# A change to a kernel

A Trainium2 kernel in Tile. Each change is traced through the code before it is run; then its result is given, and at the end why.

## The kernel

This version passes the check below.

~~~python
from contextlib import ExitStack, nullcontext
import concourse.bass as bass
import concourse.tile as tile
from concourse import bass_isa, mybir
from concourse.masks import make_identity
from concourse._compat import with_exitstack
F32 = mybir.dt.float32
F8 = mybir.dt.float8e4
AF = mybir.ActivationFunctionType
ALU = mybir.AluOpType
AX = mybir.AxisListType
P = 128
HEADS = 4
HD = P // HEADS
RS = 16
STEP = RS - 2
NR = (P - RS) // STEP + 1
NT = RS * RS
RB = 4
LB = 8
NBLK = P // RB
QW = P + 2
LN_EPS = 1e-5
BN_EPS = 1e-5
ROUND = 12582912.0
N_TAPS = 25
MAX_SCORE = 64.0
GR = 16
CW = P // 2
KD = 2 * (GR + 4)
NCK = 8
def row_chunks(start, stop, n=RB):
    return [(r, min(n, stop - r)) for r in range(start, stop, n)]
@with_exitstack
def layers(
    ctx: ExitStack,
    tc: tile.TileContext,
    safe: bool,
    flag: bass.AP,
    x: bass.AP,
    ln1_g: bass.AP,
    ln1_b: bass.AP,
    w_qkv: bass.AP,
    w_out: bass.AP,
    b_out: bass.AP,
    ln2_g: bass.AP,
    ln2_b: bass.AP,
    w_p0: bass.AP,
    b_p0: bass.AP,
    dw_k: bass.AP,
    bn_g: bass.AP,
    bn_b: bass.AP,
    w_p2: bass.AP,
    b_p2: bass.AP,
    w1: bass.AP,
    w2: bass.AP,
    gamma1: bass.AP,
    beta1: bass.AP,
    gamma2: bass.AP,
    beta2: bass.AP,
    out: bass.AP,
):
    nc = tc.nc
    B = x.shape[0]
    PSUM = bass.MemoryType.PSUM
    tag = "s" if safe else "f"
    const = ctx.enter_context(tc.tile_pool(name=f"const_{tag}", bufs=1))
    dram = ctx.enter_context(
        tc.tile_pool(name=f"dram_{tag}", bufs=1, space=bass.MemoryType.DRAM)
    )
    xf_d = [dram.tile([P, P * P], F32, name=f"xf_d{b}") for b in range(B)]
    y2_d = [dram.tile([P + 4, 2, 2 * P, CW], F32, name=f"y2_d{b}") for b in range(B)]
    cv_d = [dram.tile([P // GR, 2 * P, GR * P], F32, name=f"cv_d{b}") for b in range(B)]
    dw_d = dram.tile([2 * NCK, KD, 3, 16 * 32], F32, name="dw_d")
    pad_d = dram.tile([2 * GR + 3, 7, 2 * P], F32, name="pad_d")
    band_d = dram.tile([32, 3, KD, 2 * P], F32, name="band_d")
    c1_d = [dram.tile([P, P * P], F32, name=f"c1_d{b}") for b in range(B - 1)]
    id_d = [dram.tile([P, P * P], F32, name=f"id_d{b}") for b in range(B)]
    def vector(v, name):
        n = v.shape[0] // P
        t = const.tile([P, n], F32, name=name)
        nc.sync.dma_start(out=t, in_=v.rearrange("(h p) -> p h", p=P))
        return t
    nc.scalar.preload_act_table_set("natural_log_exp_and_others")
    ident = const.tile([P, P], F32, name="ident")
    make_identity(nc, ident)
    ones = const.tile([P, HD], F32, name="ones")
    nc.vector.memset(ones, 1.0)
    eps_t = const.tile([P, 1], F32, name="eps_t")
    nc.vector.memset(eps_t, LN_EPS)
    mhalf = const.tile([P, 2], F32, name="mhalf")
    nc.vector.memset(mhalf, -0.5)
    wqkv = const.tile([P, 3 * P], F32, name="wqkv")
    nc.sync.dma_start(out=wqkv, in_=w_qkv)
    g1, b1 = vector(ln1_g, "g1"), vector(ln1_b, "b1")
    wo = const.tile([P, P], F32, name="wo")
    nc.sync.dma_start(out=wo, in_=w_out)
    bo = vector(b_out, "bo")
    g2, b2 = vector(ln2_g, "g2"), vector(ln2_b, "b2")
    wp0 = const.tile([P, 2, P], F32, name="wp0")
    nc.sync.dma_start(out=wp0, in_=w_p0.rearrange("p (h m) -> p h m", h=2))
    bp0 = vector(b_p0, "bp0")
    with (
        tc.tile_pool(name=f"prep_{tag}", bufs=1) as prep,
        tc.tile_pool(name=f"ps_p_{tag}", bufs=1, space=PSUM) as ps_p,
    ):
        center = prep.tile([P, P], F32, name="center")
        nc.vector.tensor_scalar(center, ident, -1.0 / P, None, ALU.add)
        nc.vector.tensor_scalar(wqkv[:, :P], wqkv[:, :P], float(HD) ** -0.5, None, ALU.mult)
        pb = ps_p.tile([P, 8], F32, name="pb")
        qb = const.tile([P, 1], F32, name="qb")
        nc.tensor.matmul(pb[:, 0:1], wqkv[:, :P], b1, start=True, stop=True)
        nc.vector.tensor_copy(qb, pb[:, 0:1])
        bv = prep.tile([P, 1], F32, name="bv")
        nc.tensor.matmul(pb[:, 1:2], wqkv[:, 2 * P :], b1, start=True, stop=True)
        nc.vector.tensor_copy(bv, pb[:, 1:2])
        nc.tensor.matmul(pb[:, 2:3], wo, bv, start=True, stop=True)
        nc.vector.tensor_tensor(bo, pb[:, 2:3], bo, ALU.add)
        for h in range(2):
            nc.tensor.matmul(pb[:, 3 + h : 4 + h], wp0[:, h, :], b2, start=True, stop=True)
        nc.vector.tensor_tensor(bp0, pb[:, 3:5], bp0, ALU.add)
        nc.vector.tensor_scalar(wqkv, wqkv, g1, None, ALU.mult)
        nc.vector.tensor_scalar(wp0, wp0, g2, None, ALU.mult)
        for w in (wqkv, wp0.rearrange("p h m -> p (h m)")):
            n = w.shape[1]
            pw = ps_p.tile([P, 3 * P], F32, name="pw")
            nc.tensor.matmul(pw[:, :n], center, w, start=True, stop=True)
            nc.vector.tensor_copy(w, pw[:, :n])
    quad = const.tile([P, HEADS], F32, name="quad")
    nc.vector.tensor_reduce(quad, ident.rearrange("p (q d) -> p q d", d=32), AX.X, ALU.add)
    bands = [(b, i) for b in range(B) for i in range(NR)]
    units = [(b, 0, P // GR) for b in range(B - 1)] + [(B - 1, g, P // GR // 2) for g in (0, P // GR // 2)]
    st0 = const.tile([P, NCK, 2, 4, len(units), 6], F32, name="st0")
    with ExitStack() as actx:
        pool = lambda name, bufs, **k: actx.enter_context(
            tc.tile_pool(name=f"{name}_{tag}", bufs=bufs, **k)
        )
        xp, rp, yp, op = pool("xp", 3), pool("rp", 2), pool("yp", 2), pool("op", 2)
        y2p, up, cp = pool("y2p", 1), pool("up", 3), pool("cp", 2)
        work, dev, xnp, xfp = pool("work", 1), pool("dev", 2), pool("xnp", 3), pool("xfp", 1)
        att, attn_t = pool("att", 2 if safe else 4), pool("attn_t", 2 if safe else 3)
        rowp = pool("rowp", 4, space=bass.MemoryType.DRAM)
        small, sums = pool("small", 6), pool("sums", 1)
        ps_s, ps_o, ps_m = (pool(n, k, space=PSUM) for n, k in (("ps_s", 1), ("ps_o", 1), ("ps_m", 3)))
        y2t = [[y2p.tile([P, RB, 2, CW], F32, name=f"y2_{h}{n}") for n in range(2)] for h in range(2)]
        stores = []
        xb, xr, yr, qs, kr, ob = {}, {}, {}, {}, {}, {}
        def scratch(n):
            return up.tile([P, 32 * CW], F32, name="u")[:, :n]
        def band_matrices():
            held = {}
            def zeros():
                zero = scratch(2 * 2 * 2 * CW)
                nc.gpsimd.memset(zero, 0.0)
                held["taps"] = taps = scratch(2 * P)[:N_TAPS]
                nc.sync.dma_start(out=taps, in_=dw_k.rearrange("c o i j -> (o i j) c"))
                n = (2 * GR + 3) * 7 * 2 * P // P
                nc.sync.dma_start(
                    out=pad_d.rearrange("y x c -> (y x c)").rearrange("(p n) -> p n", p=P),
                    in_=zero[:, :n],
                )
                held["zero"] = zero
            def edges(b):
                for d in (y2_d[b][0:2], y2_d[b][P + 2 :]):
                    nc.sync.dma_start(
                        out=d.rearrange("r e c x -> (r e c x)").rearrange("(p n) -> p n", p=P),
                        in_=held["zero"],
                    )
            def padded_taps():
                for dy in range(5):
                    nc.sync.dma_start(
                        out=pad_d[GR - 1 + dy, 1:6, :], in_=held["taps"][5 * dy : 5 * dy + 5, :]
                    )
            def by_outputs(ro):
                for eo in range(2):
                    nc.sync.dma_start(
                        out=band_d[2 * ro + eo].rearrange("s (r e) c -> s r (e c)", e=2),
                        in_=bass.AP(
                            pad_d.tensor,
                            pad_d[GR - 1 - ro, 1 - eo, 0:1].offset,
                            [[4 * P, 3], [7 * 2 * P, GR + 4], [1, 4 * P]],
                        ),
                    )
            def load(c, s):
                by_m = scratch(32 * 64)[:KD].rearrange("p (m c) -> p m c", m=32)
                nc.sync.dma_start(
                    out=by_m, in_=band_d[:, s, :, c : c + 64].rearrange("m p c -> p m c")
                )
                held[c, s] = by_m
            def turn(c, s):
                by_c = scratch(32 * 64)[:KD]
                copy = nc.scalar.copy if s % 2 else nc.vector.tensor_copy
                copy(by_c.rearrange("p (c m) -> p m c", m=32), held.pop((c, s)))
                nc.sync.dma_start(
                    out=dw_d[c // 16 : (c + 64) // 16, :, s, :].rearrange("k p n -> p k n"),
                    in_=by_c.rearrange("p (k n) -> p k n", n=16 * 32),
                )
            def several(*steps):
                def run_all():
                    for s in steps:
                        s()
                return run_all
            each = lambda f, args: [lambda a=a: f(*a) for a in args]
            pieces = [(c, s) for c in range(0, 2 * P, 64) for s in range(3)]
            steps = [several(zeros, *each(edges, [(b,) for b in range(B)])), padded_taps]
            for n in range(0, GR, 2):
                steps.append(several(*each(by_outputs, [(ro,) for ro in range(n, n + 2)])))
            steps += [lambda: None]
            for n in range(0, len(pieces) + 2, 2):
                steps.append(
                    several(*each(turn, pieces[max(n - 2, 0) : n]), *each(load, pieces[n : n + 2]))
                )
            return steps
        def quantised(n, w):
            q = const.tile([P, 9, P], F8, name=f"wq{n}")
            ks = const.tile([P, 1], F32, name=f"kscale{n}")
            wq.append(q)
            kscale.append(ks)
            held = {}
            def load():
                held["w"] = scratch(9 * P)
                nc.sync.dma_start(out=held["w"], in_=w)
            def largest():
                am = small.tile([P, 1], F32, name="am")
                nc.vector.tensor_reduce(am, held["w"], AX.X, ALU.max, apply_absolute_value=True)
                held["alpha"] = small.tile([P, 1], F32, name="alpha")
                nc.gpsimd.partition_all_reduce(held["alpha"], am, P, bass_isa.ReduceOp.max)
            def scales():
                alpha = held["alpha"]
                nc.vector.tensor_scalar(alpha, alpha, 1e-12, None, ALU.add)
                nc.vector.tensor_scalar(ks, alpha, 1.0 / 105.0, None, ALU.mult)
                held["ra"] = small.tile([P, 1], F32, name="ra")
                nc.vector.reciprocal(held["ra"], alpha)
            def clip():
                nc.vector.tensor_scalar(held["w"], held["w"], held["ra"], 1.0, ALU.mult, ALU.min)
            def widen():
                nc.vector.tensor_scalar(held["w"], held["w"], -1.0, 7.0, ALU.max, ALU.mult)
            def to_int():
                nc.vector.tensor_scalar(held["w"], held["w"], ROUND, None, ALU.add)
            def to_f8():
                nc.vector.tensor_scalar(
                    q.rearrange("p t o -> p (t o)"), held["w"], ROUND, None, ALU.subtract, saturate=False
                )
            def clip_all():
                scales()
                clip()
            return [load, largest, clip_all, widen, to_int, to_f8]
        def normalise(src, n):
            held = {}
            w = n // 4
            def squares():
                held["sq"] = sq = work.tile([P, LB * P], F32, name="sq")
                nc.scalar.activation(sq[:, :n], src(), AF.Square)
            def variance():
                ps = ps_m.tile([P, 2, 256], F32, name="pm")
                for m, v in enumerate((src(), held.pop("sq"))):
                    for q in range(4):
                        nc.tensor.matmul(
                            ps[32 * q : 32 * q + 32, m, :w], ones, v[:, q * w : (q + 1) * w],
                            start=True, stop=True,
                        )
                held["rstd"] = rstd = dev.tile([P, 256], F32, name="rstd")
                rstd = rstd[:, :w]
                nc.scalar.activation(rstd, ps[:, 0, :w], AF.Square, scale=1.0 / P)
                nc.vector.scalar_tensor_tensor(
                    rstd, ps[:, 1, :w], 1.0 / P, rstd, ALU.mult, ALU.subtract
                )
                nc.vector.tensor_scalar(rstd, rstd, 0.0, None, ALU.max)
            def deviation():
                rstd = held.pop("rstd")[:, :w]
                nc.scalar.activation(rstd, rstd, AF.Ln, bias=eps_t)
                nc.scalar.activation(rstd, rstd, AF.Exp, scale=-0.5)
                held["row"] = row = rowp.tile([4, 256], F32, name="row")
                nc.scalar.dma_start(out=row[:, :w], in_=rstd[0:P:32, :])
            def spread():
                row = held.pop("row")
                held["xn"] = xn = xnp.tile([P, LB * P], F32, name="xn")
                nc.sync.dma_start(
                    out=xn[:, :n].rearrange("p (q w) -> p q w", q=4),
                    in_=bass.AP(row.tensor, row.offset, [[0, P], [256, 4], [1, w]]),
                )
            def scaled():
                xn = held.pop("xn")
                halves = [xn[:, hh * n // 2 : (hh + 1) * n // 2] for hh in range(2)]
                for hh, t in enumerate(halves):
                    nc.vector.tensor_tensor(t, t, src()[:, hh * n // 2 : (hh + 1) * n // 2], ALU.mult)
                return halves
            return squares, variance, deviation, spread, scaled
        def store(out, in_):
            stores.append((out, in_))
        def flush(n):
            for out, in_ in stores[:n]:
                nc.sync.dma_start(out=out, in_=in_)
            del stores[:n]
        def rows_of(t, r, n):
            return t[:, r : r + n, :].rearrange("p r c -> p (r c)")
        def windows(a, n):
            a = a[:, : n * P]
            return bass.AP(a.tensor, a.offset, [a.ap[0], [STEP, NR], [P, n], [1, RS]])
        def load_rows(pool, name, t, r, n):
            b, i = bands[t]
            xt = pool.tile([P, LB * P], F32, name=name)
            nc.sync.dma_start(
                out=xt[:, : n * P].rearrange("p (r c) -> p r c", c=P),
                in_=x[b, :, i * STEP + r : i * STEP + r + n, :],
            )
            return xt
        def row_blocks(t):
            return row_chunks(0 if bands[t][1] == 0 else 2, RS, LB)
        def load_ahead(t, n):
            if t + 1 < len(bands):
                nxt = row_blocks(t + 1)[n]
                xb[t + 1, nxt[0]] = load_rows(xp, "xt", t + 1, *nxt)
        def ln1_begin(t):
            b, i = bands[t]
            qs[t] = yp.tile([P, RS, P], F32, name="q")
            if i:
                nc.gpsimd.tensor_copy(rows_of(qs[t], 0, 2), rows_of(qs[t - 1], RS - 2, 2))
            for held, name in ((yr, "yr"), (kr, "kr")):
                held[t] = yp.tile([P, NR, RS, RS], F32, name=name)
                if i:
                    nc.gpsimd.tensor_copy(
                        held[t][:, :, 0:2, :], held[t - 1][:, :, RS - 2 :, :]
                    )
        def ln1_chunks(t):
            chunks = []
            for at, (r, n) in enumerate(row_blocks(t)):
                held = {}
                squares, variance, deviation, spread, scaled = normalise(lambda r=r, n=n: xb[t, r][:, : n * P], n * P)
                def second(r=r, n=n, at=at, held=held, scaled=scaled):
                    held["xn"] = scaled()
                    load_ahead(t, at)
                    for hh in range(2):
                        nc.gpsimd.tensor_copy(
                            yr[t][:, :, r + hh * n // 2 : r + (hh + 1) * n // 2, :],
                            windows(held["xn"][hh], n // 2),
                        )
                def project(m, hh, r=r, n=n // 2, held=held):
                    r = r + hh * n
                    pm = ps_m.tile([P, 512], F32, name="pm")
                    nc.tensor.matmul(
                        pm[:, : n * P], wqkv[:, m * P : (m + 1) * P], held["xn"][hh],
                        start=True, stop=True,
                    )
                    if m:
                        nc.scalar.copy(kr[t][:, :, r : r + n, :], windows(pm, n))
                    else:
                        nc.scalar.activation(
                            rows_of(qs[t], r, n), pm[:, : n * P], AF.Identity, bias=qb
                        )
                chunks.append(
                    [squares, variance, deviation, spread, second]
                    + [lambda p=project, m=m, hh=hh: p(m, hh) for hh in range(2) for m in range(2)]
                )
            return chunks
        def post_begin(t):
            b, i = bands[t]
            rows = RS if i == NR - 1 else STEP
            o = ob[t]
            if i:
                nc.gpsimd.tensor_tensor(o[:, 0:2, :], o[:, 0:2, :], ob[t - 1][:, RS - 2 :, :], ALU.add)
                nc.gpsimd.tensor_scalar(o[:, 0:2, :], o[:, 0:2, :], 0.5, 1.0, ALU.mult, ALU.mult)
            seam = o[:, :rows, STEP : STEP * NR].rearrange("p r (j c) -> p r j c", c=STEP)[:, :, :, 0:2]
            nc.gpsimd.tensor_scalar(seam, seam, 0.5, 1.0, ALU.mult, ALU.mult)
        def finished(t):
            return row_chunks(0, RS if bands[t][1] == NR - 1 else STEP, LB)
        def fetch(t, n):
            xr[t, n] = load_rows(rp, "xr", t, *finished(t)[n])
        def post_chunks(t):
            b, i = bands[t]
            chunks = []
            for at, (r, n) in enumerate(finished(t)):
                held = {}
                squares, variance, deviation, spread, scaled = normalise(
                    lambda n=n, held=held: held["xf"][:, : n * P], n * P
                )
                def project(hh, r=r, n=n, at=at, held=held):
                    if hh == 0:
                        held["xf"] = xfp.tile([P, LB * P], F32, name="xf")
                    px = slice(hh * n // 2 * P, (hh + 1) * n // 2 * P)
                    pm = ps_m.tile([P, 512], F32, name="pm")
                    po = pm[:, : n // 2 * P]
                    nc.tensor.matmul(po, wo, rows_of(ob[t], r + hh * n // 2, n // 2), start=True, stop=True)
                    nc.vector.scalar_tensor_tensor(
                        held["xf"][:, px], po, bo, xr[t, at][:, px], ALU.add, ALU.add
                    )
                    if hh:
                        store(
                            xf_d[b][:, (i * STEP + r) * P : (i * STEP + r + n) * P],
                            held["xf"][:, : n * P],
                        )
                def second(held=held, scaled=scaled):
                    held["xn"] = scaled()
                def p0(h, hh, r=r, n=n // 2, held=held):
                    row = i * STEP + r + hh * n
                    pm = ps_m.tile([P, 512], F32, name="pm")
                    nc.tensor.matmul(
                        pm[:, : n * P], wp0[:, h, :], held["xn"][hh], start=True, stop=True
                    )
                    y = y2t[h].pop(0)
                    y2t[h].append(y)
                    nc.scalar.activation(
                        y[:, :n],
                        pm[:, : n * P].rearrange("p (r c e) -> p r e c", r=n, e=2),
                        AF.Identity, bias=bp0[:, h : h + 1],
                    )
                    store(
                        y2_d[b][row + 2 : row + n + 2, :, h * P : (h + 1) * P, :].rearrange(
                            "r e p x -> p (r e) x"
                        ),
                        y[:, :n].rearrange("p r e x -> p (r e) x"),
                    )
                chunks.append(
                    [lambda p=project: p(0), lambda p=project: p(1), squares, variance, deviation, spread, second]
                    + [lambda p=p0, h=h, hh=hh: p(h, hh) for hh in range(2) for h in range(2)]
                )
            return chunks
        def conv_steps(n):
            b, g0, ng = units[n]
            nc_ = 32 // ng
            tiles = [(k, jj, c) for k in range(NCK) for jj in range(2) for c in range(0, 8, nc_)]
            steps, U, W = [], {}, {}
            def load(at):
                k, jj, c = tiles[at]
                if c == 0:
                    W[k, jj] = up.tile([P, 3, 8, 32], F32, name="w")
                ut = up.tile([P, 32 * CW], F32, name="u").rearrange(
                    "p (g c x) -> p g c x", g=ng, c=nc_
                )
                U[at] = ut
                for half in range(2):
                    ch = 32 * k + 16 * half + 8 * jj + c
                    if c == 0:
                        nc.sync.dma_start(
                            out=W[k, jj][64 * half : 64 * half + KD].rearrange("p s c m -> p s (c m)"),
                            in_=dw_d[2 * k + half, :, :, 256 * jj : 256 * jj + 256],
                        )
                    for a, z in ((0, GR), (GR, GR + 4)):
                        nc.sync.dma_start(
                            out=ut[64 * half + 2 * a : 64 * half + 2 * z].rearrange(
                                "p g c x -> p g (c x)"
                            ),
                            in_=bass.AP(
                                y2_d[b].tensor,
                                y2_d[b][GR * g0 + a, 0, ch, 0:1].offset,
                                [[2 * P * CW, 2 * (z - a)], [GR * 2 * 2 * P * CW, ng], [1, nc_ * CW]],
                            ),
                        )
            def products(at):
                k, jj, c0 = tiles[at]
                ut, wt = U.pop(at), W[k, jj]
                nj = nc_ // 4
                pc = [ps_m.tile([P, nj, ng, CW], F32, name="pm") for _ in range(2)]
                for j in range(nj):
                    for s, (a, z) in ((1, (0, CW)), (0, (1, CW)), (2, (0, CW - 1))):
                        for half in range(2):
                            hs = slice(64 * half, 64 * half + KD)
                            for q in range(4):
                                c = 4 * j + q
                                nc.tensor.matmul(
                                    pc[half][32 * q : 32 * q + 32, j, :, a:z],
                                    wt[hs, s, c0 + c, :], ut[hs, :, c, a + s - 1 : z + s - 1],
                                    start=(s == 1), stop=(s == 2),
                                )
                for half in range(2):
                    cv = cp.tile([P, nj, ng, CW], F32, name=f"c{half}")
                    nc.scalar.copy(
                        cv.rearrange("p j g x -> p (j g x)"), pc[half].rearrange("p j g x -> p (j g x)")
                    )
                    for j in range(nj):
                        nc.vector.bn_stats(
                            st0[:, k, half, 2 * jj + c0 // 4 + j, n, :], cv[:, j].rearrange("p g x -> p (g x)")
                        )
                        ch = 32 * k + 16 * half + 8 * jj + c0 + 4 * j
                        store(
                            bass.AP(
                                cv_d[b].tensor,
                                cv_d[b][g0, ch, 0:1].offset,
                                [[CW, P], [2 * P * GR * P, ng], [1, CW]],
                            ),
                            cv[:, j],
                        )
            def begin():
                load(0)
                load(1)
            steps.append(begin)
            for at in range(len(tiles)):
                def one(at=at):
                    if at + 2 < len(tiles):
                        load(at + 2)
                    products(at)
                steps.append(one)
            return steps
        def attention(t):
            b, i = bands[t]
            S = {}
            def begin():
                ob[t] = op.tile([P, RS, P], F32, name="ob")
            def queries(j, hs, r=0, n=RS):
                return qs[t][hs, r : r + n, j * STEP : j * STEP + RS]
            def region(src, j):
                return src[t][:, j].rearrange("p r c -> p (r c)")
            def values_in(j):
                pv = ps_m.tile([P, 2, P], F32, name="pm")
                for c in range(2):
                    nc.tensor.matmul(
                        pv[:, c, :], region(yr, j)[:, c * P : (c + 1) * P], wqkv[:, 2 * P :], start=True, stop=True
                    )
                v = attn_t.tile([P, 2, P], F32, name="v")
                nc.scalar.copy(v, pv)
                S["v", j] = v
            def scores(j):
                sc = [ps_s.tile([P, 2, 2, NT], F32, name=f"sc{p}") for p in range(2)]
                for kc in range(2):
                    for h in range(HEADS):
                        hs = slice(h * HD, (h + 1) * HD)
                        nc.tensor.matmul(
                            sc[h // 2][:, h % 2, kc, :].rearrange("p (r c) -> p r c", c=RS),
                            region(kr, j)[hs, kc * P : (kc + 1) * P], queries(j, hs),
                            start=True, stop=True,
                        )
                S["pt", j] = []
                for p in range(2):
                    pt = att.tile([P, 2, 2, NT], F32, name="pt")
                    nc.scalar.activation(pt, sc[p], AF.Exp)
                    S["pt", j].append(pt)
            def halves(j):
                S["sm", j] = []
                for p in range(2):
                    sm = sums.tile([P, 2, NT], F32, name=f"sm{p}")
                    pt = S["pt", j][p]
                    add = nc.vector.tensor_tensor if p else nc.gpsimd.tensor_tensor
                    add(sm, pt[:, :, 0, :], pt[:, :, 1, :], ALU.add)
                    S["sm", j].append(sm)
            def scores_safe(j):
                S["pt", j] = [att.tile([P, 2, 2, NT], F32, name="pt") for p in range(2)]
                qt = attn_t.tile([P, NT], F32, name="rd")
                nc.vector.tensor_copy(
                    qt.rearrange("p (r c) -> p r c", c=RS), queries(j, slice(0, P))
                )
                for h in range(HEADS):
                    hs = slice(h * HD, (h + 1) * HD)
                    sc = ps_s.tile([P, 2, 2, NT], F32, name=f"sc{h % 2}")
                    for c in range(2):
                        nc.tensor.matmul(
                            sc[:, 0, c, :],
                            qt[hs, c * P : (c + 1) * P], region(kr, j)[hs],
                            start=True, stop=True,
                        )
                    nmax = small.tile([P, 2], F32, name="nmax")
                    nc.vector.tensor_reduce(nmax, sc[:, 0], AX.X, ALU.max, negate=True)
                    pr = attn_t.tile([P, 2, NT], F32, name="pr")
                    den = small.tile([P, 2], F32, name="den")
                    for c in range(2):
                        nc.scalar.activation(
                            pr[:, c, :], sc[:, 0, c, :], AF.Exp, bias=nmax[:, c : c + 1],
                            accum_out=den[:, c : c + 1],
                        )
                    nc.vector.reciprocal(den, den)
                    for c in range(2):
                        nc.gpsimd.tensor_scalar(
                            pr[:, c, :], pr[:, c, :], den[:, c : c + 1], 1.0, ALU.mult, ALU.mult
                        )
                    for kc in range(2):
                        for c in range(2):
                            nc.tensor.transpose(
                                sc[:, 1, kc, c * P : (c + 1) * P], pr[:, c, kc * P : (kc + 1) * P], ident
                            )
                    nc.scalar.copy(S["pt", j][h // 2][:, h % 2], sc[:, 1])
            def values(j):
                pt, v = S.pop(("pt", j)), S.pop(("v", j))
                po = ps_o.tile([P, 2, NT], F32, name="po")
                for kc in range(2):
                    for h in range(HEADS):
                        hs = slice(h * HD, (h + 1) * HD)
                        nc.tensor.matmul(
                            po[hs, 0, :], v[:, kc, hs], pt[h // 2][:, h % 2, kc, :],
                            start=(kc == 0), stop=(kc == 1),
                        )
                if not safe:
                    sm = S.pop(("sm", j))
                    for h in range(HEADS):
                        hs = slice(h * HD, (h + 1) * HD)
                        nc.tensor.matmul(
                            po[hs, 1, :], ones, sm[h // 2][:, h % 2, :], start=True, stop=True
                        )
                o, po_ = ob[t], po[:, 0, :].rearrange("p (r c) -> p r c", c=RS)
                new = o[:, :, j * STEP + 2 if j else 0 : j * STEP + RS]
                part = attn_t.tile([P, RS, 2], F32, name="part")
                if safe:
                    nc.vector.tensor_copy(new, po_[:, :, 2 if j else 0 :])
                    if j:
                        nc.vector.tensor_copy(part, po_[:, :, 0:2])
                else:
                    rd = sums.tile([P, NT], F32, name="rd")
                    nc.vector.reciprocal(rd, po[:, 1, :])
                    rd_ = rd.rearrange("p (r c) -> p r c", c=RS)
                    nc.vector.tensor_tensor(new, po_[:, :, 2 if j else 0 :], rd_[:, :, 2 if j else 0 :], ALU.mult)
                    if j:
                        nc.vector.tensor_tensor(part, po_[:, :, 0:2], rd_[:, :, 0:2], ALU.mult)
                if j:
                    seam = o[:, :, j * STEP : j * STEP + 2]
                    nc.gpsimd.tensor_tensor(seam, seam, part, ALU.add)
            begin()
            if safe:
                return scores_safe, lambda j: None, values_in, values
            return scores, halves, values_in, values
        def beside(t):
            one = ln1_chunks(t + 1) if t + 1 < T else []
            two = post_chunks(t - 1) if t else []
            if t >= 2:
                b, i = bands[t - 2]
                if i == NR - 1 and b < B - 1:
                    todo.extend(conv_steps(b))
                    share[0] = -(-len(todo) // (NR if b < B - 2 else 5))
                elif b == B - 1 and i == 4:
                    todo.extend(conv_steps(B - 1))
                    share[0] = -(-len(todo) // 3)
            conv = [todo.pop(0) for _ in range(min(share[0], len(todo)))]
            a1, a2 = one if one else ([None] * 9,) * 2
            b1, b2 = two if two else ([None] * 11,) * 2
            if t == T:
                return [lambda: fetch(t - 1, 1), *b1, *b2, *conv]
            c = [[] for _ in range(NR)]
            for j in sorted((0, 3, 5, 7, 1, 2, 8, 4, 6)[: len(conv)]):
                c[j] = [conv.pop(0)]
            x1 = lambda: fetch(t, 0)
            x2 = (lambda: fetch(t - 1, 1)) if t else None
            return [
                ([], [x2, a1[0], *c[0]], []),
                ([a1[1]], [b1[0], b1[1], *c[1]], [a1[2], b1[2]]),
                ([b1[3]], [a1[3], *c[2]], [b1[4], a2[0]]),
                ([a2[1]], [b1[5], *c[3]], [a1[4], a2[2]]),
                ([], [b1[6], a2[3], a1[5], a1[6], *c[4]], [b2[0], b2[1], b2[2]]),
                ([b2[3]], [a1[7], a1[8], *c[5]], [b2[4], a2[4], b1[7], b1[8]]),
                ([], [b2[5], b1[9], b1[10], *c[6]], [a2[5], a2[6]]),
                ([], [b2[6], x1, a2[7], a2[8]], c[7]),
                ([], [b2[7], b2[8], *c[8]], [b2[9], b2[10]]),
            ]
        def run(steps):
            for s in steps:
                if s:
                    n = len(stores)
                    s()
                    flush(n)
        T = len(bands)
        todo, share = [], [3]
        wq, kscale = [], []
        for pair in zip(quantised(0, w1), quantised(1, w2)):
            todo.append(lambda pair=pair: [s() for s in pair])
        todo += band_matrices()
        for blk in row_blocks(0):
            xb[0, blk[0]] = load_rows(xp, "xt", 0, *blk)
        bng, bnb = vector(bn_g, "bng"), vector(bn_b, "bnb")
        wp2 = const.tile([P, 2, P], F32, name="wp2")
        nc.sync.dma_start(out=wp2, in_=w_p2.rearrange("(h p) m -> p h m", p=P))
        bp2 = vector(b_p2, "bp2")
        ga1, be1 = vector(gamma1, "ga1"), vector(beta1, "be1")
        ga2, be2 = vector(gamma2, "ga2"), vector(beta2, "be2")
        MANUAL = {
            mybir.EngineType.PE, mybir.EngineType.Activation, mybir.EngineType.DVE, mybir.EngineType.SP
        }
        with nullcontext() if safe else tc.manual_schedule(engines=MANUAL):
            ln1_begin(0)
            for steps in zip(*ln1_chunks(0)):
                run(steps)
            last = None
            for t in range(T):
                flush(len(stores))
                scores, halves, values_in, values = attention(t)
                if t + 1 < T:
                    ln1_begin(t + 1)
                for j, side in enumerate(beside(t)):
                    scores(j)
                    if last:
                        last()
                    run(side[0])
                    halves(j)
                    if j == 0 and t:
                        post_begin(t - 1)
                    run(side[1])
                    values_in(j)
                    run(side[2])
                    last = lambda j=j, values=values: values(j)
            last()
            post_begin(T - 1)
            flush(len(stores))
            run(beside(T))
            flush(len(stores))
            run(todo + conv_steps(len(units) - 1))
            flush(len(stores))
    def batchnorm(stats, n, gamma, beta, ks, name):
        mv = const.tile([P, n, 2], F32, name=f"mv{name}")
        for h in range(n):
            nc.vector.bn_aggr(mv[:, h, :], stats[h].rearrange("p c s -> p (c s)"))
        return affine(mv[:, :, 0], mv[:, :, 1], n, gamma, beta, ks, name)
    def affine(mean, var, n, gamma, beta, ks, name):
        rs = const.tile([P, n], F32, name=f"rs{name}")
        if ks is None:
            nc.vector.tensor_scalar(rs, var, BN_EPS, None, ALU.add)
        else:
            nc.vector.tensor_scalar(rs, var, ks, None, ALU.mult)
            nc.vector.tensor_scalar(rs, rs, ks, BN_EPS, ALU.mult, ALU.add)
        nc.gpsimd.tensor_tensor(rs, rs, mhalf[:, :n], ALU.pow)
        scale = const.tile([P, n], F32, name=f"scale{name}")
        nc.vector.tensor_tensor(scale, rs, gamma, ALU.mult)
        if ks is not None:
            nc.vector.tensor_scalar(scale, scale, ks, None, ALU.mult)
        shift = const.tile([P, n], F32, name=f"shift{name}")
        nc.vector.tensor_tensor(shift, mean, scale, ALU.mult)
        nc.vector.tensor_tensor(shift, beta, shift, ALU.subtract)
        return scale, shift
    mv0 = const.tile([P, 2, 2], F32, name="mv0")
    with (
        tc.tile_pool(name=f"bn0_{tag}", bufs=1) as bn0,
        tc.tile_pool(name=f"ps_q_{tag}", bufs=1, space=PSUM) as ps_q,
    ):
        nk = NCK * 2 * 4
        mv = bn0.tile([P, 2, nk], F32, name="mvp")
        flat = st0.rearrange("p k a j n s -> p (k a j) (n s)")
        for k in range(nk):
            nc.vector.bn_aggr(mv[:, :, k], flat[:, k, :])
        sq = bn0.tile([P, nk], F32, name="sqp")
        nc.vector.tensor_tensor(sq, mv[:, 0, :], mv[:, 0, :], ALU.mult)
        nc.vector.tensor_tensor(mv[:, 1, :], mv[:, 1, :], sq, ALU.add)
        all1 = bn0.tile([P, 1], F32, name="all1")
        nc.vector.memset(all1, 1.0 / 32)
        pq = ps_q.tile([P, 2, 2], F32, name="pq")
        for m in range(2):
            ex = bn0.tile([P, nk, 4], F32, name=f"ex{m}")
            for q in range(4):
                nc.vector.tensor_scalar(ex[:, :, q], mv[:, m, :], quad[:, q : q + 1], None, ALU.mult)
            for h in range(2):
                nc.tensor.matmul(
                    pq[:, m, h : h + 1],
                    ex.rearrange("p k q -> p (k q)")[:, h * P : (h + 1) * P], all1,
                    start=True, stop=True,
                )
        nc.vector.tensor_copy(mv0, pq)
        sq0 = bn0.tile([P, 2], F32, name="sq0")
        nc.vector.tensor_tensor(sq0, mv0[:, 0, :], mv0[:, 0, :], ALU.mult)
        nc.vector.tensor_tensor(mv0[:, 1, :], mv0[:, 1, :], sq0, ALU.subtract)
    sc0, sh0 = affine(mv0[:, 0, :], mv0[:, 1, :], 2, bng, bnb, None, "0")
    if not safe:
        with (
            tc.tile_pool(name="prep2", bufs=1) as prep,
            tc.tile_pool(name="ps_p2", bufs=1, space=PSUM) as ps_p,
        ):
            sq = prep.tile([P, 2 * P], F32, name="sq")
            nc.vector.tensor_tensor(sq, wqkv[:, : 2 * P], wqkv[:, : 2 * P], ALU.mult)
            all1 = prep.tile([P, P], F32, name="all1")
            nc.vector.memset(all1, 1.0)
            pn = ps_p.tile([P, 2 * P], F32, name="pn")
            nc.tensor.matmul(pn, all1, sq, start=True, stop=True)
            norm = prep.tile([P, 2 * HEADS], F32, name="norm")
            nc.vector.tensor_reduce(
                norm, pn.rearrange("p (h d) -> p h d", d=HD), AX.X, ALU.add
            )
            mask = prep.tile([P, HEADS], F32, name="mask")
            nc.vector.tensor_reduce(
                mask, ident.rearrange("p (h d) -> p h d", d=HD), AX.X, ALU.add
            )
            qb2 = prep.tile([P, 1], F32, name="qb2")
            nc.vector.tensor_tensor(qb2, qb, qb, ALU.mult)
            nc.vector.tensor_scalar(mask, mask, qb2, None, ALU.mult)
            pq = ps_p.tile([P, HEADS], F32, name="pq")
            nc.tensor.matmul(pq, all1, mask, start=True, stop=True)
            bound = prep.tile([P, HEADS], F32, name="bound")
            nc.vector.tensor_scalar(bound, norm[:, :HEADS], float(P), None, ALU.mult)
            nc.vector.tensor_tensor(bound, pq, bound, ALU.add)
            nc.vector.tensor_tensor(bound, bound, norm[:, HEADS:], ALU.mult)
            top = prep.tile([P, 1], F32, name="top")
            nc.vector.tensor_reduce(top, bound, AX.X, ALU.max)
            nc.vector.tensor_scalar(
                flag, top[0:1, :], MAX_SCORE**2 / (2.0 * P), None, ALU.is_ge
            )
    st1 = const.tile([P, B * NBLK, 6], F32, name="st1")
    st2 = const.tile([P, B * NBLK, 6], F32, name="st2")
    q1p = ctx.enter_context(tc.tile_pool(name="q1p", bufs=1))
    ps_c = ctx.enter_context(tc.tile_pool(name="ps_c", bufs=4, space=PSUM))
    def padded(pool, name):
        q = pool.tile([P, QW, QW], F8, name=name)
        nc.gpsimd.memset(q[:, 0, :], 0.0)
        nc.gpsimd.memset(q[:, QW - 1, :], 0.0)
        nc.gpsimd.memset(q[:, 1 : QW - 1, 0:1], 0.0)
        nc.gpsimd.memset(q[:, 1 : QW - 1, QW - 1 :], 0.0)
        return q
    def conv3x3(q, w, k):
        pc = ps_c.tile([P, RB, P], F32, name="pc")
        for t in range(9):
            dy, dx = divmod(t, 3)
            nc.tensor.matmul(
                pc, w[:, t, :], q[:, k * RB + dy : k * RB + dy + RB, dx : dx + P],
                start=(t == 0), stop=(t == 8),
            )
        return pc
    def stats_of(st, n, pc):
        nc.vector.bn_stats(st[:, n, :], pc.rearrange("p r c -> p (r c)"))
    blocks = [(b, k) for b in range(B) for k in range(NBLK)]
    c1_s = q1p.tile([P, P * P], F32, name="c1_s")
    q1 = [padded(q1p, f"q1_{b}") for b in range(B)]
    with (
        tc.tile_pool(name="ld", bufs=3) as ld,
        tc.tile_pool(name="bw", bufs=2) as bw,
        tc.tile_pool(name="ps_b", bufs=2, space=PSUM) as ps_b,
    ):
        loaded = {}
        def load(n):
            b, k = blocks[n]
            px = slice(k * RB * P, (k + 1) * RB * P)
            cv = ld.tile([P, 2, RB * P], F32, name="cv")
            nc.sync.dma_start(
                out=cv,
                in_=cv_d[b][k // 4].rearrange("(h p) n -> p h n", p=P)[
                    :, :, k % 4 * RB * P : (k % 4 + 1) * RB * P
                ],
            )
            xf = ld.tile([P, RB * P], F32, name="xfl")
            nc.sync.dma_start(out=xf, in_=xf_d[b][:, px])
            loaded[n] = cv, xf
        def first_conv(n):
            b, k = blocks[n]
            px = slice(k * RB * P, (k + 1) * RB * P)
            pc = conv3x3(q1[b], wq[0], k)
            stats_of(st1, n, pc)
            o = bw.tile([P, RB * P], F32, name="c1") if b < B - 1 else c1_s[:, px]
            nc.scalar.copy(o, pc.rearrange("p r c -> p (r c)"))
            if b < B - 1:
                nc.sync.dma_start(out=c1_d[b][:, px], in_=o)
        load(0)
        load(1)
        for n, (b, k) in enumerate(blocks):
            if n + 2 < len(blocks):
                load(n + 2)
            cv, xf = loaded.pop(n)
            ge = bw.tile([P, 2, RB * P], F32, name="ge")
            for h in range(2):
                nc.scalar.activation(
                    ge[:, h, :].rearrange("p (r c e) -> p r e c", r=RB, e=2),
                    cv[:, h, :].rearrange("p (r e c) -> p r e c", r=RB, e=2),
                    AF.Gelu, bias=sh0[:, h : h + 1], scale=sc0[:, h : h + 1],
                )
            nc.scalar.activation(ge, ge, AF.Gelu)
            pb = ps_b.tile([P, RB * P], F32, name="pb")
            for h in range(2):
                nc.tensor.matmul(pb, wp2[:, h, :], ge[:, h, :], start=(h == 0), stop=(h == 1))
            y = ld.tile([P, RB * P], F32, name="y")
            nc.vector.scalar_tensor_tensor(y, pb, bp2, xf, ALU.add, ALU.add)
            nc.sync.dma_start(out=id_d[b][:, k * RB * P : (k + 1) * RB * P], in_=y)
            a = bw.tile([P, RB * P], F32, name="a")
            nc.gpsimd.tensor_scalar(a, y, 1.0, 0.0, ALU.min, ALU.max)
            nc.vector.tensor_scalar(a, a, 15.0, ROUND, ALU.mult, ALU.add)
            nc.vector.tensor_scalar(
                q1[b][:, 1 + k * RB : 1 + (k + 1) * RB, 1 : 1 + P],
                a.rearrange("p (r c) -> p r c", c=P), ROUND, None, ALU.subtract, saturate=False,
            )
            if k:
                first_conv(n - 1)
            if k == NBLK - 1:
                first_conv(n)
    sc1, sh1 = batchnorm([st1], 1, ga1, be1, kscale[0], "1")
    nc.vector.tensor_scalar(sc1, sc1, 15.0, None, ALU.mult)
    nc.vector.tensor_scalar(sh1, sh1, 15.0, None, ALU.mult)
    q2 = [padded(q1p, f"q1_{b}") for b in range(B)]
    ew = ctx.enter_context(tc.tile_pool(name="ew", bufs=3))
    firsts = {}
    def second_conv(n):
        b, k = blocks[n]
        pc = conv3x3(q2[b], wq[1], k)
        stats_of(st2, n, pc)
        if b == B - 1:
            nc.scalar.copy(
                c1_s[:, k * RB * P : (k + 1) * RB * P], pc.rearrange("p r c -> p (r c)")
            )
    def load_first(n):
        b, k = blocks[n]
        px = slice(k * RB * P, (k + 1) * RB * P)
        if b == B - 1:
            firsts[n] = c1_s[:, px]
            return
        firsts[n] = ew.tile([P, RB * P], F32, name="c1l")
        nc.sync.dma_start(out=firsts[n], in_=c1_d[b][:, px])
    load_first(0)
    load_first(1)
    for n, (b, k) in enumerate(blocks):
        if n + 2 < len(blocks):
            load_first(n + 2)
        a = ew.tile([P, RB * P], F32, name="a")
        nc.scalar.activation(a, firsts.pop(n), AF.Relu, bias=sh1, scale=sc1)
        nc.vector.tensor_scalar(a, a, 15.0, ROUND, ALU.min, ALU.add)
        nc.vector.tensor_scalar(
            q2[b][:, 1 + k * RB : 1 + (k + 1) * RB, 1 : 1 + P],
            a.rearrange("p (r c) -> p r c", c=P), ROUND, None, ALU.subtract, saturate=False,
        )
        if k:
            second_conv(n - 1)
        if k == NBLK - 1:
            second_conv(n)
    sc2, sh2 = batchnorm([st2], 1, ga2, be2, kscale[1], "2")
    idt = {}
    def load_id(n):
        b, k = blocks[n]
        t = ew.tile([P, RB * P], F32, name="idt")
        nc.sync.dma_start(out=t, in_=id_d[b][:, k * RB * P : (k + 1) * RB * P])
        idt[n] = t
    order = [m for k in range(NBLK) for m in (*range((B - 1) * k, (B - 1) * (k + 1)), (B - 1) * NBLK + k)]
    load_id(order[0])
    load_id(order[1])
    for at, n in enumerate(order):
        b, k = blocks[n]
        if at + 2 < len(order):
            load_id(order[at + 2])
        if b < B - 1:
            pc = conv3x3(q2[b], wq[1], k).rearrange("p r c -> p (r c)")
        else:
            pc = c1_s[:, k * RB * P : (k + 1) * RB * P]
        z = ew.tile([P, RB * P], F32, name="z")
        nc.scalar.activation(z, pc, AF.Identity, bias=sh2, scale=sc2)
        nc.vector.tensor_tensor(z, z, idt.pop(n), ALU.add)
        nc.sync.dma_start(
            out=out[b, :, k * RB : (k + 1) * RB, :].rearrange("c r w -> c (r w)"), in_=z
        )
def conv_seq_kernel(tc: tile.TileContext, *args: bass.AP):
    nc = tc.nc
    with tc.tile_pool(name="flag", bufs=1) as fp:
        flag = fp.tile([1, 1], mybir.dt.int32, name="flag")
        layers(tc, False, flag, *args)
        large = nc.values_load(flag[0:1, 0:1])
        with tc.If(large > 0):
            layers(tc, True, flag, *args)
_INS = [
    "x", "L0_conv_ln1_g", "L0_conv_ln1_b", "L0_conv_w_qkv", "L0_conv_w_out", "L0_conv_b_out",
    "L0_conv_ln2_g", "L0_conv_ln2_b", "L0_conv_w_p0", "L0_conv_b_p0", "L0_conv_dw_k",
    "L0_conv_bn_g", "L0_conv_bn_b", "L0_conv_w_p2", "L0_conv_b_p2", "L1_conv_w1", "L1_conv_w2",
    "L1_conv_gamma1", "L1_conv_beta1", "L1_conv_gamma2", "L1_conv_beta2",
]
def kernel(**inputs):
    import numpy as _np
    import concourse.bacc as _bacc
    import concourse.tile as _tile
    from concourse import mybir as _mybir
    from concourse.bass_utils import run_bass_kernel_spmd as _run
    nc = _bacc.Bacc("TRN2", target_bir_lowering=False, num_devices=1)
    arrays, args = {}, []
    for name in _INS:
        a = _np.asarray(inputs[name])
        if name in ("L1_conv_w1", "L1_conv_w2"):
            o, i = a.shape[:2]
            a = a.transpose(1, 2, 3, 0).reshape(i, 9 * o)
        a = _np.ascontiguousarray(a)
        arrays[f"in_{name}_dram"] = a
        args.append(nc.dram_tensor(f"in_{name}_dram", a.shape, _mybir.dt.from_np(a.dtype), kind="ExternalInput").ap())
    args.append(nc.dram_tensor("out_0_dram", tuple(inputs["x"].shape), _mybir.dt.float32, kind="ExternalOutput").ap())
    with _tile.TileContext(nc) as tc:
        conv_seq_kernel(tc, *args)
    r = _run(nc, [arrays], core_ids=[0])
    return r.results[0]["out_0_dram"]
~~~

## The check

Each version is built for the chip and then run in the instruction-level simulator with its race detector on. The run must end, and the outputs must be finite and agree with the reference within bounds. A version can fail by a data race, a semaphore race, a deadlock, NaN or inf, wrong values, a read of memory that it has not written, or a refusal by the build. The simulator fills memory that was never written with NaN and refuses most reads of bytes that still belong to an earlier tile. Tile gives a tile its slot at its first write; tiles of one tag take their slots in the order in which the code first writes them, while other ready work may be reordered; a deadlock over slots is found when the kernel is built. The race detector takes semaphore waits and drains, with what follows from them, as order. Queue order serves between TensorE's matmuls and transposes, except in the row-tile case below; on another engine it does not order a compute instruction's write after an earlier compute instruction's read, whatever the distance. It also counts as data races, when nothing orders them, two engines on one PSUM bank and 32-partition quadrant, reads included; two matmuls from different row tiles of one tiling mode into one bank and quadrant; and two Pool instructions in which different Q7 cores both read or both write the same 16 partitions, the cores being counted from each operand's start partition. A wait on an engine's compute instruction covers its earlier compute instructions. Most reads of SBUF or PSUM bytes last written under another tensor's name are refused, padding included.

## Change 1, to the kernel above

~~~diff
--- before.py
+++ after.py
@@ -129,19 +129,22 @@
     quad = const.tile([P, HEADS], F32, name="quad")
     nc.vector.tensor_reduce(quad, ident.rearrange("p (q d) -> p q d", d=32), AX.X, ALU.add)
     bands = [(b, i) for b in range(B) for i in range(NR)]
-    units = [(b, 0, P // GR) for b in range(B - 1)] + [(B - 1, g, P // GR // 2) for g in (0, P // GR // 2)]
+    units = [(b, 0, P // GR) for b in range(B - 1)] + [(B - 1, g, n) for g, n in ((0, 4), (4, 2), (6, 2))]
     st0 = const.tile([P, NCK, 2, 4, len(units), 6], F32, name="st0")
     with ExitStack() as actx:
         pool = lambda name, bufs, **k: actx.enter_context(
             tc.tile_pool(name=f"{name}_{tag}", bufs=bufs, **k)
         )
-        xp, rp, yp, op = pool("xp", 3), pool("rp", 2), pool("yp", 2), pool("op", 2)
+        rp, op = pool("rp", 2), pool("op", 2)
         y2p, up, cp = pool("y2p", 1), pool("up", 3), pool("cp", 2)
         work, dev, xnp, xfp = pool("work", 1), pool("dev", 2), pool("xnp", 3), pool("xfp", 1)
+        rowp = pool("rowp", 4, space=bass.MemoryType.DRAM)
+        small = pool("small", 6)
+        ps_s, ps_o, ps_m = (pool(n, k, space=PSUM) for n, k in (("ps_s", 1), ("ps_o", 1), ("ps_m", 3)))
+        bctx = actx.enter_context(ExitStack())
+        pool = lambda name, bufs: bctx.enter_context(tc.tile_pool(name=f"{name}_{tag}", bufs=bufs))
+        xp, yp, sums = pool("xp", 3), pool("yp", 2), pool("sums", 1)
         att, attn_t = pool("att", 2 if safe else 4), pool("attn_t", 2 if safe else 3)
-        rowp = pool("rowp", 4, space=bass.MemoryType.DRAM)
-        small, sums = pool("small", 6), pool("sums", 1)
-        ps_s, ps_o, ps_m = (pool(n, k, space=PSUM) for n, k in (("ps_s", 1), ("ps_o", 1), ("ps_m", 3)))
         y2t = [[y2p.tile([P, RB, 2, CW], F32, name=f"y2_{h}{n}") for n in range(2)] for h in range(2)]
         stores = []
         xb, xr, yr, qs, kr, ob = {}, {}, {}, {}, {}, {}
@@ -415,26 +418,30 @@
                     + [lambda p=p0, h=h, hh=hh: p(h, hh) for hh in range(2) for h in range(2)]
                 )
             return chunks
-        def conv_steps(n):
+        def weights(wt, k, jj):
+            for half in range(2):
+                nc.sync.dma_start(
+                    out=wt[64 * half : 64 * half + KD].rearrange("p s c m -> p s (c m)"),
+                    in_=dw_d[2 * k + half, :, :, 256 * jj : 256 * jj + 256],
+                )
+        def conv_steps(n, up=up, cp=cp, ahead=2, all_w=None):
             b, g0, ng = units[n]
-            nc_ = 32 // ng
+            nc_ = min(8, 32 // ng)
             tiles = [(k, jj, c) for k in range(NCK) for jj in range(2) for c in range(0, 8, nc_)]
             steps, U, W = [], {}, {}
             def load(at):
                 k, jj, c = tiles[at]
-                if c == 0:
+                if all_w:
+                    W[k, jj] = all_w[k, jj]
+                elif c == 0:
                     W[k, jj] = up.tile([P, 3, 8, 32], F32, name="w")
-                ut = up.tile([P, 32 * CW], F32, name="u").rearrange(
+                    weights(W[k, jj], k, jj)
+                ut = up.tile([P, 32 * CW], F32, name="u")[:, : ng * nc_ * CW].rearrange(
                     "p (g c x) -> p g c x", g=ng, c=nc_
                 )
                 U[at] = ut
                 for half in range(2):
                     ch = 32 * k + 16 * half + 8 * jj + c
-                    if c == 0:
-                        nc.sync.dma_start(
-                            out=W[k, jj][64 * half : 64 * half + KD].rearrange("p s c m -> p s (c m)"),
-                            in_=dw_d[2 * k + half, :, :, 256 * jj : 256 * jj + 256],
-                        )
                     for a, z in ((0, GR), (GR, GR + 4)):
                         nc.sync.dma_start(
                             out=ut[64 * half + 2 * a : 64 * half + 2 * z].rearrange(
@@ -481,13 +488,13 @@
                             cv[:, j],
                         )
             def begin():
-                load(0)
-                load(1)
+                for at in range(ahead):
+                    load(at)
             steps.append(begin)
             for at in range(len(tiles)):
                 def one(at=at):
-                    if at + 2 < len(tiles):
-                        load(at + 2)
+                    if at + ahead < len(tiles):
+                        load(at + ahead)
                     products(at)
                 steps.append(one)
             return steps
@@ -615,12 +622,19 @@
                     share[0] = -(-len(todo) // (NR if b < B - 2 else 5))
                 elif b == B - 1 and i == 4:
                     todo.extend(conv_steps(B - 1))
-                    share[0] = -(-len(todo) // 3)
+                    share[0] = NR
+                elif b == B - 1 and i == 6:
+                    todo.extend(conv_steps(B))
             conv = [todo.pop(0) for _ in range(min(share[0], len(todo)))]
             a1, a2 = one if one else ([None] * 9,) * 2
             b1, b2 = two if two else ([None] * 11,) * 2
             if t == T:
-                return [lambda: fetch(t - 1, 1), *b1, *b2, *conv]
+                c = conv[:8] + [None] * (8 - len(conv[:8]))
+                todo[:0] = conv[8:]
+                return [
+                    *b1[:4], c[0], b1[4], c[1], c[2], b1[5], c[3], b1[6], *b2[:4], b1[7], b1[8], b2[4],
+                    b1[9], b1[10], c[4], b2[5], c[5], c[6], b2[6], c[7], *b2[7:],
+                ]
             c = [[] for _ in range(NR)]
             for j in sorted((0, 3, 5, 7, 1, 2, 8, 4, 6)[: len(conv)]):
                 c[j] = [conv.pop(0)]
@@ -685,9 +699,19 @@
             last()
             post_begin(T - 1)
             flush(len(stores))
-            run(beside(T))
+            fetch(T - 1, 1)
+            bctx.close()
+            wall = actx.enter_context(tc.tile_pool(name=f"wall_{tag}", bufs=1))
+            tail = actx.enter_context(tc.tile_pool(name=f"tail_{tag}", bufs=4))
+            all_w = {}
+            for n, s in enumerate(beside(T)):
+                if n < 2 * NCK:
+                    k = divmod(n, 2)
+                    all_w[k] = wall.tile([P, 3, 8, 32], F32, name=f"w{n}")
+                    weights(all_w[k], *k)
+                run([s])
             flush(len(stores))
-            run(todo + conv_steps(len(units) - 1))
+            run(todo + conv_steps(len(units) - 1, tail, tail, 4, all_w))
             flush(len(stores))
     def batchnorm(stats, n, gamma, beta, ks, name):
         mv = const.tile([P, n, 2], F32, name=f"mv{name}")
~~~

### Trace

1. The hunks in order.
- `units`: the last image becomes (0,4), (4,2), (6,2); `st0` grows by one unit.
- Pools: `xp, yp, sums, att, attn_t` move into `bctx`, opened last; the other pools stay in `actx`.
- `weights()` is split out; `conv_steps` takes `up, cp, ahead, all_w`; `nc_ = min(8, 32 // ng)`; tile `u` is sliced.
- `begin` and `one` use `ahead`.
- `beside`: share `NR`, a new trigger at `i == 6`, and an interleaved list for `t == T`.
- Tail: `fetch`, `bctx.close()`, pools `wall` and `tail`, 16 resident weight tiles, and the last unit with `ahead` 4.

2. Units and shapes. For ng=8, nc_=4 and there are 32 tiles. For ng=4, nc_=8 and there are 16. For ng=2, min(8,16)=8 and there are 16. `pc` is [P,nj,ng,64]: 512 floats for ng=8 (nj=1) and for ng=4 (nj=2), and 256 for ng=2, so one bank suffices. The `st0` index `2*jj + c0//4 + j` stays in 0..3, and n reaches B+1 of B+2. Every slot read by `bn_aggr` is written. Group sizes are 512, 256, 128 and 128; unequal sizes (512 and 256) were already mixed.

3. Is the `u` slice fully written? For ng=2 it covers 2·8·64=1024 floats. The two DMAs per half fill partitions 64·half to 64·half+40, with `[.., ng], [1, nc_*CW]`. Matmuls read only `hs`, 40 partitions, inside the 1024 floats. The last unit reads y2 rows up to 96+16+19=131 of 132. No unwritten byte is read.

4. Accumulation. In `products`, j=0 runs s=1 (start), 0, 2 to completion, then j=1 starts. The second start clears bits over the same bank and quadrant, as the Trainium skill's PSUM page states, but j=0 is already complete. The halves are separate row tiles and use separate `pc` banks. Values hold.

5. Are the rows stored when the loads start? At `i == 4` (t=T-3) bands 0..4 are finished, which is rows 0..69; the unit (0,4) needs rows through 65. At `i == 6` (t=T-1) rows 0..97 are finished; the unit (4,2) needs 96+2, so its last row is 97. That is exact, and `flush(len(stores))` at the head of each t has issued those stores before the loads are traced. The last unit follows `flush(len(stores))` after `beside(T)`.

6. Step counts. At T-3, 17 steps are queued and 9 run; at T-2, 8 run; at T-1, 17 are added and 9 run; at T, 8 remain and fill `c[0..7]`. Image B-2 adds 33 steps at 7 per band, done in five bands, before `i == 4`. The T list uses b1[0..10], b2[0..10] and eight conv steps: 30 entries, above the 16 needed for `all_w`.

7. Single buffers in the T list. `xf` (1 buffer): b1[6] precedes b2[0]. `sq` (1): b1[3] precedes b2[2]. `y2t` tiles are reused without a new tile, so a deferred store must be traced before the overwrite: b1[7]'s store is flushed after b1[8], and b2[7] comes far later. `run([s])` applies the same `flush(n)`. Closed.

8. Are tiles of closed pools used afterwards? `post_chunks(T-1)` uses `ob` (op), `xr` (rp), `xf`, `xn`, `sq`, `rstd`, `rowp`, `y2t`, all in `actx`. `fetch` uses rp. The conv steps use `up`, `cp`. Attention's `last()` and `post_begin(T-1)` precede the close. The order of closing is last in, first out: `bctx` sits on top, then wall and tail take its place. Tile orders their first DMA behind the releases of the old tiles.

9. Space, in bytes. bctx fast: xp 12288 + yp 2·(8192+9216+9216)=53248 + sums 5120 + att 16384 + attn_t 3·(1024+128)=3456 gives 90496. wall is 16·3072=49152; tail is 4·(8192+1024+1024)=40960; together 90112, under 90496. In safe, bctx is 12288+53248+8192+2·4224=82176, so wall and tail set the peak at 90112.
The rest of `actx`: rp 8192, op 16384, y2p 8192, up 33792, cp 8192, work 4096, dev 2048, xnp 12288, xfp 4096: 97280. `small` with 32-byte padding is 576 fast, 960 safe.
B is not printed; the later phase (`c1_s` 65536, 16900 per image, ld 24576, bw 16384) does not fit at B=5, so B is at most 4. For B=4, const is 7040 in larger tiles + 992 small + `st0` 9216 + `st1`, `st2` 6144 = 23392. With 32 for the flag, fast totals 97280+576+90496+23392+32=211776, and safe 97280+960+90112+23392+32=211776. The Trainium skill's SBUF page gives about 208 KiB usable, 212992. About 1,200 bytes remain; a smaller B leaves more.

10. Lookahead 4 with 4 buffers: does it deadlock? `load(at + ahead)` is traced before `products(at)`, so u[4] needs the slot of u[0] while products(0) is still to come. The slot is taken at the first write, a DMA on SP. SP order: u[0..3], u[4], u[5], store(0), u[6], store(1) and so on. The u[4] DMA waits for products(0) on TensorE. What does products(0) need? u[0], `all_w[0,0]` and a pm slot, all fed by earlier entries.
Middle trip, at=6: SP blocks on u[10] until products(6) ends. Products(6) needs pm slots, freed by the ScalarE copy of at=5 into cv, whose slot needs store(1). Store(1) is flushed at the end of step 2, ahead of u[10]. The copy of at=6 needs store(2), flushed in step 3, also ahead. Last trip: from at=12 no load is issued. There is no cycle, only less prefetch than the number suggests.
The code of `manual_schedule` is not printed; it names engines, so per-engine order is what the lines show. The safe pass already writes both `pt` tiles of j before `values(j-1)` reads the old two in two buffers, so such tracing is not refused in itself.

11. Lookahead 2 with `up` of 3: u and w have at most three live tiles each, and load(at+2) takes the slot of at-1. The switch from unit B-1 to B starts after the last products. Closed.

12. SP blocking at the tail: the first `wall` DMA waits for the attention's last readers, which sit earlier on TensorE, VectorE and GpSimd and need nothing later on SP. `spread` and the store flushes merely wait behind. No new instruction is placed on GpSimd, and the added DMAs are plain SP copies.

13. Weighing. The riskiest new access is u[at+4] into the slot of u[at], traced before its readers; it closes because store(at-4) is flushed before that load on SP. The second risk is the narrow space sum, which still fits. No certain fault was found, so the forecast is a pass.

Verdict before the run: it passes the check (chance of passing: 77 in 100).

### Result

The version passed the check.

## Why change 1 passed

A near version read memory that it had not written, or went out of bounds:

~~~text
RuntimeError: Attempt to read data for sbuf tensor st0_149 (id: 24) accessed memory that's partially uninitialized
~~~

From that version to this one:

~~~diff
--- before.py
+++ after.py
@@ -630,5 +630,6 @@
             b1, b2 = two if two else ([None] * 11,) * 2
             if t == T:
-                c = [todo.pop(0) if todo else None for _ in range(8)]
+                c = conv[:8] + [None] * (8 - len(conv[:8]))
+                todo[:0] = conv[8:]
                 return [
                     *b1[:4], c[0], b1[4], c[1], c[2], b1[5], c[3], b1[6], *b2[:4], b1[7], b1[8], b2[4],
~~~

The riskiest place is the hand-over of the last eight steps of unit B in `beside(T)`. The unit has 17 steps: `begin` and 16 products. `share[0] = NR` lets nine run at T-1, so eight stay queued. At T the line `conv = [todo.pop(0) for _ in range(min(share[0], len(todo)))]` takes min(9, 8) = 8 and empties `todo`. The passing version keeps them: `c = conv[:8] + [None] * (8 - len(conv[:8]))`, with `todo[:0] = conv[8:]` returning any surplus.

The near version had `c = [todo.pop(0) if todo else None for _ in range(8)]`. `todo` was already empty, so all eight entries were `None`, `run` skipped them, and `conv` was dropped. Products 8 to 15, k = 4 to 7, never ran, so their `bn_stats` never filled `st0[:, k, half, ..., n, :]` for n = B. The later `bn_aggr(mv[:, :, k], flat[:, k, :])` reads every unit, which matches the partly uninitialized `st0_149`. The message does not name the reading instruction; that `bn_aggr` is likely the one.

The deciding rule is the check's: most reads of bytes never written are refused, and this one was, as the message shows. What the near version would do on a chip was not run.

The trace in hindsight. The forecast was right. Step 6 decided it: 17 queued at T-1, nine run, and "at T, 8 remain and fill `c[0..7]`", which is exactly what the near version lost; step 2 had said that every slot read by `bn_aggr` is written. The recounts hold: 30 entries in the T list, 90496 and 90112 bytes, totals of 211776. Step 10 rested on the unprinted code of `manual_schedule`, and step 9 on an unprinted B, bounded at 4 by a sum. The pass settles both doubts for this build: the build found no slot deadlock with four tiles ahead in four buffers, and the pools fit.

To carry over. When work is handed out from a shared queue in a change to a schedule, check that each popped step is either run or put back, down to the last trip, since a dropped step leaves its statistics slots unwritten for the later aggregation.
